# A change to a kernel

A Trainium2 kernel in Tile for eight cores. Each change is traced through the code before it is run; then its result is given, and at the end why.

## The inputs

From the reference program:

~~~python
kernel_name = 'mk_sandwich_d1_jaxref_r4_9863d5'
~~~

The reference program's inputs, by name, type and shape, before any split over the cores:

~~~text
L0_attn_hidden_states: bfloat16 [2, 2048, 1024]
L0_attn_w_qkv: bfloat16 [1536, 1024]
L0_attn_b_qkv: bfloat16 [1536]
L0_attn_w_dense: bfloat16 [1024, 1024]
L0_attn_b_dense: bfloat16 [1024]
L0_ffn_W_base: bfloat16 [1024, 1024]
L0_ffn_b_base: bfloat16 [1024]
L0_ffn_W_router: bfloat16 [8, 1024]
L0_ffn_A: bfloat16 [8, 16, 1024]
L0_ffn_B: bfloat16 [8, 1024, 16]
~~~

## The kernel

This version passes the check below. Parts that the changes do not touch are left out, as marked.

~~~python
import functools
import itertools
import numpy as np
import ml_dtypes
from concourse import mybir
import concourse.bass as bass
from concourse.masks import make_identity
ACT = mybir.ActivationFunctionType
ALU = mybir.AluOpType
F32 = mybir.dt.float32
BF = mybir.dt.bfloat16
ALL8 = ("core_a", "core_b", "hbm")
EPS = 1e-5
SM_SCALE = 1.0 / 32.0
PACE = 1.1, 0.8
WARM = 0.5
SAFE_LO, SAFE_HI = 1e-25, 1e25
def input_shard_spec():
    return {
        "L0_attn_hidden_states": ("core_a", None, None),
        "L0_attn_w_qkv": (None, ALL8),
        "L0_attn_w_dense": (None, ("core_a", "core_b")),
        "L0_ffn_W_base": (None, ALL8),
        "L0_ffn_W_router": (None, ALL8),
        "L0_ffn_A": (None, None, ALL8),
        "L0_ffn_B": (None, ALL8, None),
    }
def _rope_table():
    inv = (1.0 / 1000000.0 ** (np.arange(0, 32, 2, dtype=np.float32) / 32)).astype(np.float32)
    d = np.arange(128) % 32
    tab = np.zeros((4, 128, 2, 512), np.float32)
    for c in range(4):
        tok = ((4 * np.arange(8)[:, None] + c) * 64 + np.arange(64)[None, :]).reshape(-1).astype(np.float32)
        ang = (tok[None, :] * inv[d % 16][:, None]).astype(np.float32)
        tab[c, :, 0] = np.cos(ang)
        tab[c, :, 1] = np.where(d < 16, -1.0, 1.0)[:, None] * np.sin(ang)
    return tab.reshape(4, 128, 2, 4, 128).transpose(0, 1, 3, 2, 4).astype(ml_dtypes.bfloat16)
def _consts():
    t = np.zeros((128, 320), np.float32)
    for k in range(128):
        t[k, k] = 1.0
        t[k, 128 + (k ^ 16)] = 1.0
        t[k, 256 + k % 64 + 1 : 320] = -1e30
    return t.astype(ml_dtypes.bfloat16)
def _select():
    t = np.zeros((16, 8, 128), np.float32)
    for g in range(8):
        t[g, g] = 1.0
        t[8 + g, g] = 1.0
    return t.astype(ml_dtypes.bfloat16)
def kernel(tc, ins, outs):
    nc = tc.nc
    x_in = ins["L0_attn_hidden_states"]
    w_qkv, b_qkv = ins["L0_attn_w_qkv"], ins["L0_attn_b_qkv"]
    w_dense, b_dense = ins["L0_attn_w_dense"], ins["L0_attn_b_dense"]
    W_base, b_base = ins["L0_ffn_W_base"], ins["L0_ffn_b_base"]
    W_router, A_in, B_in = ins["L0_ffn_W_router"], ins["L0_ffn_A"], ins["L0_ffn_B"]
    out = outs[0]
    G = [list(range(8))]
    pid_sp = nc.sync.partition_id()
    pid_dv = nc.vector.partition_id()
    rope_dram = nc.inline_tensor(_rope_table(), name="rope_tab")
    const_dram = nc.inline_tensor(_consts(), name="const_tab")
    sel_dram = nc.inline_tensor(_select(), name="sel_tab")
    c_sp = nc.sync.snap(pid_sp % 4)
    c_dv = nc.vector.snap(pid_dv % 4)
    b4_sp = nc.sync.snap(pid_sp // 4 * 4)
    b4_dv = nc.vector.snap(pid_dv // 4 * 4)
    VG = nc.dram_tensor("vgather", [8, 9, 64, 264], BF)
    OB = [nc.dram_tensor("ogather%d" % t, [8, 128, 1024], BF) for t in range(4)]
    with (
        tc.tile_pool(name="const", bufs=1) as cst,
        tc.tile_pool(name="wts", bufs=1) as wts,
        tc.tile_pool(name="work", bufs=2) as wk,
        tc.tile_pool(name="pp", bufs=4) as ppool,
        tc.tile_pool(name="small", bufs=3) as sm,
        tc.tile_pool(name="psS", bufs=2, space=bass.MemoryType.PSUM) as psS,
        tc.tile_pool(name="psV", bufs=2, space=bass.MemoryType.PSUM) as psV,
        tc.tile_pool(name="psO", bufs=1, space=bass.MemoryType.PSUM) as psO,
    ):
        WKV = wts.tile([128, 8, 512], BF, name="WKV")
        WQ = wts.tile([128, 8, 1024], BF, name="WQ")
        WD = wts.tile([128, 8, 1024], BF, name="WD")
        WF = wts.tile([128, 8, 1288], BF, name="WF")
        KG = wts.tile([128, 72, 2, 64], BF, name="KG")
        KGv = KG[:].rearrange("p (r b) h k -> p r b (h k)", r=8)
        FL = wts.tile([128, 8, 16], BF, name="FL")
        shared = [WKV[:], WQ[:], WD[:], WF[:], KG[:], FL[:], VG[:]] + [o[:] for o in OB]
        with tc.collective(replica_groups=G, shared_outs=shared, sems=22) as cc:
            sems = list(cc.sems)
            def bcast(dst, src, pattern, *acq):
                s = sems.pop(0)
                inc = cc.remote_dma_broadcast_einops(dst, src, remote_sem=s, repeat=pattern)
                cc.wait_inc(s, inc, acquire=list(acq))
            warm_in = cst.tile([1, 8], F32, name="warm_in")
            ctab = cst.tile([128, 320], BF, name="ctab")
            ident, perm, cmask = ctab[:, 0:128], ctab[:, 128:256], ctab[:, 256:320]
            w_nat = wts.tile([96, 16, 128], BF, name="w_nat")
            wv = w_qkv[:, :].rearrange("(k e p) f -> p e k f", k=8, e=2)
            wnv = w_nat[:].rearrange("p (k e) f -> p e k f", e=2)
            nc.scalar.dma_start(out=wnv[:, 1], in_=wv[:, 1])
            nc.scalar.dma_start(out=ctab[:], in_=const_dram[:, :])
            nc.vector.memset(warm_in[:], 0.0)
            nc.scalar.activation(out=warm_in[:], in_=warm_in[:], func=ACT.Exp)
            xt = wts.tile([128, 4, 1024], BF, name="xt")
            xv = x_in[0].rearrange("(t jj c i) f -> c jj i t f", c=4, i=64, jj=2)
            def load_x(lo, hi):
                for jj in range(2):
                    nc.sync.dma_start(
                        out=xt[jj * 64 : jj * 64 + 64, lo:hi, :],
                        in_=xv[bass.ds(c_sp, 1), jj, :, lo:hi].rearrange("c i t f -> (c i) t f"),
                    )
            zero = cst.tile([64, 264], BF, name="zero")
            nc.gpsimd.memset(zero[:], 0.0)
# ... lines 115 to 117 left out
            brow = cst.tile([12, 128], BF, name="brow")
# ... lines 119 to 121 left out
            bv = cst.tile([1, 256], BF, name="bv")
# ... lines 123 to 126 left out
            ones1 = cst.tile([1, 128], BF, name="ones1")
            nc.gpsimd.memset(ones1[:], 1.0)
            onesb = cst.tile([128, 128], BF, name="onesb")
            nc.gpsimd.memset(onesb[:], 1.0)
            euler = cst.tile([128, 1], F32, name="euler")
            nc.gpsimd.memset(euler[:], float(np.e))
            mhalf = cst.tile([128, 1], F32, name="mhalf")
            nc.gpsimd.memset(mhalf[:], -0.5)
            iota8 = cst.tile([128, 8], F32, name="iota8")
# ... lines 136 to 138 left out
            def banks(*tags):
                turn = itertools.cycle(tags)
                def get(dt_, n):
                    tag = next(turn)
                    t_ = (psV if tag == "acc" else psO).tile([128, 512], F32, tag=tag, name="p_" + tag)
                    return t_[:].bitcast(dt_)[:, :n] if dt_ != F32 else t_[:, :n]
                get.skip = lambda: next(turn)
                return get
            bank_a, bank_b, bank_all = banks("oA"), banks("oB"), banks("oA", "oB", "acc", "acc")
            def stage(n):
                return wk.tile([128, 1288], BF, tag="stage", name="stage", bufs=3)[:, :n]
            order = tc.manual_schedule()
            order.__enter__()
            def warm(n, pool=psV, tag="acc"):
                ps = pool.tile([128, 512 if pool is psV else 1024], F32, tag=tag, name="warm")
                for _ in range(n):
                    nc.tensor.matmul(ps[:, 0:320], lhsT=ident, rhs=ctab[:], start=True, stop=True)
            ptw = [None, None]
            for e in (1, 0):
                ptw[e] = psS.tile([128, 1024], F32, tag="S", name="ptw")[:].bitcast(BF)[:, 0:1024]
# ... lines 159 to 173 left out
            rope = cst.tile([128, 4, 2, 128], BF, name="rope")
            def load_rope(lo, hi):
                nc.sync.dma_start(
                    out=rope[:, lo:hi], in_=rope_dram[bass.ds(c_sp, 1), :, lo:hi].rearrange("c p t s i -> (c p) t s i")
                )
            def behind(src_, *dsts):
                for dst in dsts:
                    nc.vector.tensor_scalar(out=dst, in0=src_, scalar1=0.0, scalar2=None, op0=ALU.mult)
# ... lines 182 to 184 left out
            biasT = cst.tile([128, 10], F32, name="biasT")
            pt = bank_a(BF, 1024)
            nc.tensor.transpose(pt[:, 0:12], brow[:], ident[0:12, 0:12])
            bsrc = pt[:, 0:12].rearrange("p (h s) -> p h s", h=2)
# ... lines 189 to 194 left out
            def rstd_of(mv):
                r = sm.tile([128, 1], F32, tag="rstd", name="rstd")
                ve = sm.tile([128, 1], F32, tag="ve", name="ve")
                nc.vector.tensor_scalar(out=ve[:], in0=mv[:, 1:2], scalar1=EPS, scalar2=None, op0=ALU.add)
                nc.gpsimd.tensor_tensor(out=r[:], in0=ve[:], in1=mhalf[:], op=ALU.pow)
                return r
            def stats():
                return sm.tile([128, 2, 6], F32, tag="st", name="st")
            def moments(st):
                mv = sm.tile([128, 2], F32, tag="mv", name="mv")
                nc.vector.bn_aggr(out=mv[:], in_=st[:].rearrange("p a b -> p (a b)"))
                return mv[:, 0:1], rstd_of(mv)
            def scaled(dst, src, mr):
                nc.vector.tensor_scalar(
                    out=dst, in0=src, scalar1=mr[0], scalar2=mr[1][:], op0=ALU.subtract, op1=ALU.mult
                )
            def half(n):
                return slice(n * 512, n * 512 + 512)
            def transposed(dst, src, pt, act=False):
                for n in range(2):
                    for k in range(4 * n, 4 * n + 4):
                        nc.tensor.transpose(pt[:, k * 128 : k * 128 + 128], src[:, k * 128 : k * 128 + 128], ident)
                    if act:
                        d = dst[:, 4 * n : 4 * n + 4].rearrange("p k c -> p (k c)")
                        if n == 0:
                            nc.scalar.copy(out=d, in_=pt[:, half(n)])
                        else:
                            nc.vector.tensor_copy(out=d, in_=pt[:, half(n)])
                if not act:
                    nc.vector.tensor_copy(out=dst.rearrange("p k c -> p (k c)"), in_=pt)
            class Rope:
                def __init__(self, dst3, ps, bias_cols, nblk, t, act):
                    self.dst3, self.ps, self.nblk, self.t = dst3, ps, nblk, t
                    self.qb = wk.tile([128, 512], BF, tag="qb", name="qb")[:, : 128 * nblk]
# ... lines 229 to 234 left out
                    else:
                        nc.vector.tensor_tensor(
                            out=self.blocks(self.qb),
                            in0=self.blocks(ps),
                            in1=bias_cols.unsqueeze(2).broadcast_to([128, nblk, 128]),
                            op=ALU.add,
                        )
                def blocks(self, a):
                    return a.rearrange("p (b t) -> p b t", b=self.nblk)
                def turn(self):
                    nblk = self.nblk
                    qs = wk.tile([128, 512], BF, tag="qs", name="qs", bufs=1)[:, : 128 * nblk]
                    nc.vector.stream_shuffle(out=qs, in_=self.qb, mask=[d ^ 16 for d in range(32)])
                    t1 = wk.tile([128, 512], BF, tag="t1", name="t1", bufs=1)[:, : 128 * nblk]
                    t2 = wk.tile([128, 512], BF, tag="t2", name="t2", bufs=1)[:, : 128 * nblk]
                    cos = rope[:, self.t, 0].unsqueeze(1).broadcast_to([128, nblk, 128])
                    sin = rope[:, self.t, 1].unsqueeze(1).broadcast_to([128, nblk, 128])
                    nc.vector.tensor_tensor(out=self.blocks(t1), in0=self.blocks(self.qb), in1=cos, op=ALU.mult)
                    nc.vector.tensor_tensor(out=self.blocks(t2), in0=self.blocks(qs), in1=sin, op=ALU.mult)
                    four = lambda a: a.rearrange("p (b j q) -> p b j q", b=nblk, j=2)
                    nc.vector.tensor_tensor(out=self.dst3, in0=four(t1), in1=four(t2), op=ALU.add)
            VGf = VG[:, :, :, :].rearrange("r b p f -> (r b) p f")
            src_dv, src_sp = [], []
# ... lines 258 to 264 left out
            row3 = nc.sync.snap((b4_sp + 3) * 9)
            sent, turned = set(), set()
            xnT, Kd, Vd = {}, {}, {}
            KX = wts.tile([128, 2, 2, 64], BF, name="KX")
            VX56 = wts.tile([128, 264], BF, name="VX56")
            VX7 = wts.tile([128, 264], BF, name="VX7")
            def norm_stats(t):
                st = stats()
                for n in range(2):
                    nc.vector.bn_stats(out=st[:, n, :], in_=xt[:, t, half(n)])
                return moments(st)
            def norm_scale(t, mr):
                xn = wk.tile([128, 1024], BF, tag="xnx", name="xnx", bufs=1)
                scaled(xn[:], xt[:, t, :], mr)
                return xn
            def norm_turn(t, xn, ps, act=False):
                xT = wts.tile([128, 8, 128], BF, name="xnT%d" % t)
                transposed(xT[:], xn[:], ps(BF, 1024), act)
                xnT[t] = xT
            def piece(t, ps, act=False):
                xT = xnT[t]
                bank = ps(F32, 512)
                for h in range(2):
                    for k in range(8):
                        nc.tensor.matmul(
                            bank[:, h * 128 : h * 128 + 128],
                            lhsT=WKV[:, k, h * 128 : h * 128 + 128],
                            rhs=xT[:, k, :],
                            start=(k == 0),
                            stop=(k == 7),
                        )
                    yield 0.53
                kown = wk.tile([128, 2, 2, 64], BF, tag="kown", name="kown")
                kdst3 = kown[:].rearrange("p j h q -> p h j q")
                if act:
                    turn = Rope(kdst3, bank[:, 0:256], biasT[:, 8:10], 2, t, act)
                vps = ps(F32, 256) if act else bank[:, 256:512]
                for k in range(8):
                    nc.tensor.matmul(vps, lhsT=xT[:, k, :], rhs=WKV[:, k, 256:512], start=(k == 0), stop=False)
                    if k == 3:
                        if act:
                            turn.turn()
                        yield 0.53
                nc.tensor.matmul(vps, lhsT=ones1[:], rhs=bv[:], start=False, stop=True)
                yield 0.6
                if not act:
                    turn = Rope(kdst3, bank[:, 0:256], biasT[:, 8:10], 2, t, act)
                kdst = KGv[:, :, 1 + 2 * t : 3 + 2 * t, :].rearrange("p r b f -> p r (b f)")
                ksend = lambda: bcast(kdst, kown[:].rearrange("p j h q -> p (j h q)"), "R p f -> S p R f", kdst)
                if act:
                    ksend()
                vown = wk.tile([128, 8, 33], BF, tag="vown", name="vown")
                nc.gpsimd.memset(vown[:, :, 32:33], 1.0)
                vsrc = vps.rearrange("p (k d) -> p k d", k=8)
                if act:
                    nc.scalar.copy(out=vown[:, :, 0:32], in_=vsrc)
                else:
                    nc.vector.tensor_copy(out=vown[:, :, 0:32], in_=vsrc)
                vdst = VG[:, 1 + 2 * t : 3 + 2 * t, :, :].rearrange("r b p f -> r (b p) f")
                if not act:
                    turn.turn()
                    ksend()
                bcast(vdst, vown[:].rearrange("p k d -> p (k d)"), "R p f -> S R p f", vdst)
                sent.add(t)
                return kown
            def gather_k(t):
                kd = wts.tile([128, 2, 2, 4, 64], BF, name="Kd%d" % t)
                for r in range(4):
                    nc.vector.tensor_copy(out=kd[:, :, :, r, :], in_=KG[:, bass.ds(src_dv[r] + 2 * t, 2)])
                for i in range(2):
                    Kd[2 * t + i] = kd[:, i]
                if t < 2:
                    nc.vector.tensor_copy(
                        out=KX[:, :, t, :],
                        in_=KG[:, bass.ds((b4_dv + 3) * 9 + 2 + 2 * t, 1)].rearrange("p b h k -> p (b h) k"),
                    )
            def gather_v(t):
                vd = wts.tile([128, 2, 2, 264], BF, name="Vd%d" % t)
# ... lines 343 to 355 left out
            bd_b = cst.tile([128, 1024], BF, name="bd_b")
            bb_b = cst.tile([128, 1024], BF, name="bb_b")
            nat = {}
            def load_tail():
                wd_nat = nat["wd_nat"] = wts.tile([128, 8, 2, 64], BF, name="wd_nat")
# ... lines 361 to 366 left out
                wb_nat = nat["wb_nat"] = wts.tile([128, 8, 128], BF, name="wb_nat")
                nc.sync.dma_start(out=wb_nat[:], in_=W_base[:, :].rearrange("(n p) d -> p n d", p=128))
                a_nat = nat["a_nat"] = wts.tile([128, 128], BF, name="a_nat")
                nc.sync.dma_start(out=a_nat[:], in_=A_in[:, :, :].rearrange("e r d -> (e r) d"))
                r_nat = nat["r_nat"] = wts.tile([8, 128], BF, name="r_nat")
                nc.sync.dma_start(out=r_nat[:], in_=W_router[:, :])
                bb_nat = nat["bb_nat"] = wts.tile([128, 8, 16], BF, name="bb_nat")
# ... lines 374 to 376 left out
            def tail_weights(ps):
                wd_nat, wb_nat, a_nat, r_nat, bb_nat = (nat[k] for k in ("wd_nat", "wb_nat", "a_nat", "r_nat", "bb_nat"))
                md = stage(1024)
                pt = ps(BF, 1024)
                for n in range(8):
                    nc.tensor.transpose(
                        pt[:, n * 128 : n * 128 + 128], wd_nat[:, n].rearrange("p k d -> p (k d)"), ident
                    )
                nc.vector.tensor_copy(out=md, in_=pt)
                yield 0.5
                bcast(WD[:], md, "R p f -> S p R f", WD[:])
                yield ("gap", 1)
                mf = stage(1288)
                pt = ps(BF, 1024)
                for n in range(8):
                    nc.tensor.transpose(pt[:, n * 128 : n * 128 + 128], wb_nat[:, n], ident)
                nc.vector.tensor_copy(out=mf[:, 0:1024], in_=pt)
                yield 0.5
                pt = ps(BF, 1024)
                nc.tensor.transpose(pt[:, 0:128], a_nat[:], ident)
                nc.tensor.transpose(pt[:, 128:136], r_nat[:], ident[0:8, 0:8])
                nc.tensor.transpose(pt[:, 136:264], bb_nat[:].rearrange("p e r -> p (e r)"), ident)
                nc.vector.tensor_copy(out=mf[:, 1024:1288], in_=pt[:, 0:264])
                yield 0.2
                bcast(WF[:], mf, "R p f -> S p R f", WF[:])
            QT = [wts.tile([128, 2, 2, 4, 64], BF, name="QT%d" % t) for t in range(4)]
            def project_half(t, h, ps, act=False):
                bank = ps(F32, 512)
                for blk in range(4):
                    c0 = (h * 4 + blk) * 128
                    for k in range(8):
                        nc.tensor.matmul(
                            bank[:, blk * 128 : blk * 128 + 128],
                            lhsT=WQ[:, k, c0 : c0 + 128],
                            rhs=xnT[t][:, k, :],
                            start=(k == 0),
                            stop=(k == 7),
                        )
                    yield 0.53
                turn = Rope(QT[t][:, :, h].rearrange("p j b q -> p b j q"), bank, biasT[:, 4 * h : 4 * h + 4], 4, t, act)
                turn.turn()
                turned.add((t, h))
            PX = [wts.tile([128, 1024], BF, name="PX%d" % u) for u in range(2)]
            REC = wts.tile([128, 16, 8], F32, name="REC")
            ctxT = {}
            def attention(slots, maxima=None):
                todo = []
                step = 0
                def flush(upto):
                    while todo and todo[0][0] <= upto:
                        todo.pop(0)[1]()
                for j in slots:
                    t, jj = j // 2, j % 2
                    if jj == 0:
                        ctxT[t] = wk.tile([128, 8, 128], BF, tag="ctxT", name="ctxT", bufs=4)
                    yield ("slot", j)
                    mrow = maxima(j) if maxima is not None else None
                    for u in range(2):
# ... lines 435 to 441 left out
                        for n, tl in enumerate(tiles):
                            if tl == "x6" and mrow is None:
                                part = (PX[u][64:128], VX56[64:128])
                            else:
# ... lines 446 to 462 left out
            def scores(j, u, tl, mrow):
                t, jj = j // 2, j % 2
                q = QT[t]
                S = psS.tile([128, 1024], F32, tag="S", name="S")
                krows = slice(0, 128)
                if mrow is None:
                    n = int(max(WARM - spent[0], 0.0) * 1950)
                    for lo in range(0, n, 512):
                        m = min(n - lo, 512)
                        nc.tensor.matmul(S[:, 0:m], lhsT=ident, rhs=WKV[:, 0, 0:m], start=True, stop=True)
                    spent[0] = max(spent[0] - WARM, 0.0)
                if mrow is not None and tl == "x" and j == 5:
                    krows = slice(0, 64)
                elif tl == "x6":
                    krows = slice(64, 128)
                last = mrow is None
                for h in range(2):
                    for bk in range(2):
# ... lines 481 to 483 left out
                        rhs = q[rows, jj, h].rearrange("p b q -> p (b q)")
                        if tl == "x" and j == 5 or tl == "x6":
                            mine = slice(64, 128) if tl == "x6" else slice(0, 64)
                            nc.tensor.matmul(o[mine], lhsT=KX[rows, h, 0, :], rhs=rhs, start=True, stop=last)
# ... lines 488 to 509 left out
                if mrow is not None:
                    nc.vector.tensor_scalar(
                        out=S[krows, :], in0=S[krows, :], scalar1=2000.0, scalar2=None, op0=ALU.min
                    )
                if tl == "x" and j == 5 and mrow is None:
                    P = PX[u]
                elif tl == (j, 0):
                    P = ppool.tile([128, 1024], BF, tag="Pd", name="Pd", bufs=2)
                else:
                    P = ppool.tile([128, 1024], BF, tag="P", name="P")
                nc.scalar.activation(out=P[krows, :], in_=S[krows, :], func=ACT.Exp, scale=SM_SCALE)
                if tl == (j, 0):
# ... lines 522 to 529 left out
                    )
                if tl == "x" and j == 5:
                    return P[0:64], VX56[0:64]
                if tl == "x6":
# ... lines 534 to 537 left out
            class Group:
                def __init__(self, j, u, count):
                    self.j, self.u, self.count, self.n = j, u, count, 0
                    self.bank = None
                def weigh(self, P, V):
                    if self.bank is None:
                        self.bank = psV.tile([128, 512], F32, tag="acc", name="acc")
                        self.acc = self.bank[:, 0:264].rearrange("p (g d) -> p g d", g=8)
                    for h in range(2):
                        for bk in range(2):
                            kv = 4 * h + 2 * self.u + bk
                            for p in range(2):
                                c0 = bk * 512 + h * 256 + p * 128
                                nc.tensor.matmul(
                                    self.acc[:, h * 4 + bk * 2 + p, :],
                                    lhsT=P[:, c0 : c0 + 128],
                                    rhs=V[:, kv * 33 : kv * 33 + 33],
                                    start=(self.n == 0 and h == 0 and bk == 0 and p == 0),
                                    stop=(self.n == self.count - 1),
                                    skip_group_check=True,
                                )
                    self.n += 1
                def normalise(self):
                    rec = REC[:, 2 * self.j + self.u, :].unsqueeze(2)
                    nc.vector.reciprocal(out=rec, in_=self.acc[:, :, 32:33])
                    self.cn = wk.tile([128, 8, 32], BF, tag="cn", name="cn")
                    nc.vector.tensor_tensor(
                        out=self.cn[:], in0=self.acc[:, :, 0:32], in1=rec.broadcast_to([128, 8, 32]), op=ALU.mult
                    )
                def transpose(self):
                    t, jj = self.j // 2, self.j % 2
                    pt = self.bank[:, 264:392].bitcast(BF)
                    cf = self.cn[:].rearrange("p g d -> p (g d)")
                    for h in range(2):
                        nc.tensor.transpose(pt[:, h * 128 : h * 128 + 128], cf[:, h * 128 : h * 128 + 128], ident)
                    dst = ctxT[t][:].rearrange("p (h u e) t -> p u h e t", h=2, u=2)[:, self.u]
                    nc.vector.tensor_copy(
                        out=dst[:, :, :, jj * 64 : jj * 64 + 64], in_=pt.rearrange("p (h e q) -> p h e q", h=2, e=2)
                    )
                    done.add((self.j, self.u))
            done, SEL, spent = set(), [None], [0.0]
            def row_maxima(j):
                t, jj = j // 2, j % 2
                out_ = []
                for u in range(2):
                    mneg = sm.tile([128, 8], F32, tag="mneg", name="mneg")
                    for bk in range(2):
                        rows = slice(32 * (2 * u + bk), 32 * (2 * u + bk) + 32)
                        for h in range(2):
                            for p in range(2):
                                g = bk * 4 + h * 2 + p
                                lq = QT[t][rows, jj, h, 2 * p : 2 * p + 2, :].rearrange("p e q -> p (e q)")
                                S = psS.tile([128, 1024], F32, tag="S", name="S")
# ... lines 591 to 600 left out
                                m2 = sm.tile([128, 2], F32, tag="m2", name="m2")
# ... lines 602 to 604 left out
                                if j >= 5:
                                    n0, vm = {5: (1, VMX[:, 0:64]), 6: (1, VMX[:, 64:128]), 7: (2, VMX[:, 128:256])}[j]
                                    o = bank_a(F32, 64 * n0)
                                    rk = KX[rows, h, 0:n0, :].rearrange("p n k -> p (n k)")
                                    nc.tensor.matmul(o, lhsT=lq, rhs=rk, start=True, stop=False)
# ... lines 610 to 615 left out
                    mhl = sm.tile([128, 16], BF, tag="mhl", name="mhl")
# ... lines 617 to 620 left out
                    mT = sm.tile([16, 128], BF, tag="mT", name="mT")
# ... lines 622 to 624 left out
            def route(hp):
                lg = sm.tile([128, 136], F32, tag="lg", name="lg", bufs=2)
                nc.vector.tensor_copy(out=lg[:], in_=hp)
                mx = sm.tile([128, 8], F32, tag="mx", name="mx")
                ix = sm.tile([128, 8], mybir.dt.uint32, tag="ix", name="ix")
                nc.vector.max_with_indices(mx[:], ix[:], lg[:, 128:136])
                df = sm.tile([128, 1], F32, tag="df", name="df")
                nc.vector.tensor_tensor(out=df[:], in0=mx[:, 1:2], in1=mx[:, 0:1], op=ALU.subtract)
                ee = sm.tile([128, 1], F32, tag="ee", name="ee")
                nc.gpsimd.tensor_tensor(out=ee[:], in0=euler[:], in1=df[:], op=ALU.pow)
                ixf = sm.tile([128, 2], F32, tag="ixf", name="ixf")
                nc.vector.tensor_copy(out=ixf[:], in_=ix[:, 0:2])
                yield ("gap", 2)
                ep = sm.tile([128, 1], F32, tag="ep", name="ep")
                nc.vector.tensor_scalar(out=ep[:], in0=ee[:], scalar1=1.0, scalar2=0.5, op0=ALU.add, op1=ALU.mult)
                ww = sm.tile([128, 2], F32, tag="ww", name="ww")
                nc.vector.reciprocal(out=ww[:, 0:1], in_=ep[:])
                nc.vector.tensor_tensor(out=ww[:, 1:2], in0=ww[:, 0:1], in1=ee[:], op=ALU.mult)
                g1 = sm.tile([128, 8], F32, tag="g1", name="g1")
                g2 = sm.tile([128, 8], F32, tag="g2", name="g2")
                for g, n in ((g1, 0), (g2, 1)):
# ... lines 646 to 648 left out
                    )
                nc.vector.tensor_tensor(out=g1[:], in0=g1[:], in1=g2[:], op=ALU.add)
                hw = sm.tile([128, 128], BF, tag="hw", name="hw", bufs=2)
                nc.vector.tensor_tensor(
# ... lines 653 to 658 left out
            def post(t, fin, ps_):
                y = wk.tile([128, 1024], BF, tag="y", name="y")
                st = stats()
                for n in range(2):
                    ps = ps_(F32, 512)
                    for k in range(8):
                        nc.tensor.matmul(ps, lhsT=ctxT[t][:, k, :], rhs=WD[:, k, half(n)], start=(k == 0), stop=(k == 7))
                        if k % 2:
                            yield 0.53
                    nc.vector.tensor_tensor(out=y[:, half(n)], in0=ps, in1=bd_b[:, half(n)], op=ALU.add)
                    nc.vector.bn_stats(out=st[:, n, :], in_=y[:, half(n)])
                    yield ("gap", n)
                mr = moments(st)
                yield ("gap", 2)
                yn = wk.tile([128, 1024], BF, tag="yn", name="yn")
                scaled(yn[:], y[:], mr)
                x1 = wk.tile([128, 1024], BF, tag="x1", name="x1")
                nc.vector.tensor_tensor(out=x1[:], in0=yn[:], in1=xt[:, t, :], op=ALU.add)
                yield ("gap", 1)
                st = stats()
                for n in range(2):
                    nc.vector.bn_stats(out=st[:, n, :], in_=x1[:, half(n)])
                mr = moments(st)
                yield ("gap", 3)
                xn = wk.tile([128, 1024], BF, tag="xn", name="xn")
                scaled(xn[:], x1[:], mr)
                yield ("gap", 2)
                xT = wk.tile([128, 8, 128], BF, tag="x1T", name="x1T")
                transposed(xT[:], xn[:], ps_(BF, 1024))
                yield 0.5
                yield ("gap", 2)
                hp = ps_(F32, 136)
                for k in range(8):
# ... lines 692 to 695 left out
                y2 = wk.tile([128, 1024], BF, tag="y", name="y")
                st = stats()
                for n in range(2):
                    ps = ps_(F32, 512)
                    for k in range(8):
                        nc.tensor.matmul(ps, lhsT=xT[:, k, :], rhs=WF[:, k, half(n)], start=(k == 0), stop=False)
                        if k % 2:
                            yield 0.53
                        if n == 0 and k == 5:
                            hw = run(gate)
                    if n == 0:
                        yield ("hold", 1)
                        pt = ps_(BF, 128)
                        nc.tensor.transpose(pt, hw[:], ident)
                        hwT = sm.tile([128, 128], BF, tag="hwT", name="hwT", bufs=2)
                        nc.vector.tensor_copy(out=hwT[:], in_=pt)
                        ps_.skip()
                        yield ("hold", 2)
                    nc.tensor.matmul(ps, lhsT=hwT[:], rhs=WF[:, 4 * n : 4 * n + 4, 1160:1288], start=False, stop=True)
                    nc.vector.tensor_tensor(out=y2[:, half(n)], in0=ps, in1=bb_b[:, half(n)], op=ALU.add)
                    nc.vector.bn_stats(out=st[:, n, :], in_=y2[:, half(n)])
                    yield 0.27
                yield ("gap", 1)
                mr = moments(st)
                yield ("gap", 2)
                yn = wk.tile([128, 1024], BF, tag="yn", name="yn")
                scaled(yn[:], y2[:], mr)
                fin.append(wk.tile([128, 1024], BF, tag="fin", name="fin", bufs=1))
                nc.vector.tensor_tensor(out=fin[0][:], in0=yn[:], in1=x1[:], op=ALU.add)
            early_dense = []
            def dense_part(u):
                for n in range(2):
                    for k in range(8):
                        if k // 2 % 2 == u:
                            nc.tensor.matmul(
                                early_dense[n], lhsT=ctxT[3][:, k, :], rhs=WD[:, k, half(n)], start=(k == 0), stop=False
                            )
                        if k % 4 == 3 - 2 * (1 - u):
                            yield 0.53
                    if u == 1:
                        nc.tensor.matmul(early_dense[n], lhsT=ones1[:], rhs=bd_b[0:1, half(n)], start=False, stop=True)
            def start_dense(ps):
                while any(th.parts for th in threads[:-1]) or not {(6, 0), (6, 1), (7, 0)} <= done:
                    yield ("gap", 1)
                early_dense.extend(ps(F32, 512) for n in range(2))
                yield from dense_part(0)
            def post_last(t, fin, between):
                ps_all = banks("acc", "acc")
                def shift_of(mr):
                    b = sm.tile([128, 1], F32, tag="shift", name="shift")
                    nc.vector.tensor_scalar(
                        out=b[:], in0=mr[0], scalar1=mr[1][:], scalar2=-1.0, op0=ALU.mult, op1=ALU.mult
                    )
                    return b
                st = stats()
                if not early_dense:
                    S = psS.tile([128, 1024], F32, tag="S", name="S")
                    early_dense.extend(S[:, half(n)] for n in range(2))
                    run(dense_part(0))
                D = early_dense
                run(dense_part(1))
                for n in range(2):
                    nc.vector.bn_stats(out=st[:, n, :], in_=D[n])
                yield 1.9
                warm(14)
                mr = moments(st)
                z = wk.tile([128, 1024], BF, tag="y", name="y")
                st = stats()
                for n in range(2):
                    nc.vector.scalar_tensor_tensor(
                        out=z[:, half(n)], in0=D[n], scalar=mr[1][:], in1=xt[:, t, half(n)], op0=ALU.mult, op1=ALU.add
                    )
                    nc.vector.bn_stats(out=st[:, n, :], in_=z[:, half(n)])
                b1 = shift_of(mr)
                mr = moments(st)
                warm(14)
                yield 1.9
                xn = wk.tile([128, 1024], BF, tag="xn", name="xn")
                for n in range(2):
                    scaled(xn[:, half(n)], z[:, half(n)], mr)
                xT = wk.tile([128, 8, 128], BF, tag="x1T", name="x1T")
                transposed(xT[:], xn[:], ps_all(BF, 1024), act=True)
                hp = ps_all(F32, 136)
                for k in range(8):
                    nc.tensor.matmul(hp, lhsT=xT[:, k, :], rhs=WF[:, k, 1024:1160], start=(k == 0), stop=(k == 7))
                S = psS.tile([128, 1024], F32, tag="S", name="S")
                for n in range(2):
                    for k in range(8):
                        nc.tensor.matmul(S[:, half(n)], lhsT=xT[:, k, :], rhs=WF[:, k, half(n)], start=(k == 0), stop=False)
                    nc.tensor.matmul(S[:, half(n)], lhsT=ones1[:], rhs=bb_b[0:1, half(n)], start=False, stop=False)
                hw = yield from route(hp)
                x1 = wk.tile([128, 1024], BF, tag="x1", name="x1")
                nc.vector.tensor_scalar(out=x1[:], in0=z[:], scalar1=b1[:], scalar2=None, op0=ALU.add)
                between()
                pt = ps_all(BF, 128)
                nc.tensor.transpose(pt, hw[:], ident)
                hwT = sm.tile([128, 128], BF, tag="hwT", name="hwT", bufs=2)
                nc.vector.tensor_copy(out=hwT[:], in_=pt)
                st = stats()
                for n in range(2):
                    nc.tensor.matmul(
                        S[:, half(n)], lhsT=hwT[:], rhs=WF[:, 4 * n : 4 * n + 4, 1160:1288], start=False, stop=True
                    )
                    nc.vector.bn_stats(out=st[:, n, :], in_=S[:, half(n)])
                mr = moments(st)
                b2 = shift_of(mr)
                yn = wk.tile([128, 1024], BF, tag="yn", name="yn")
                f = wk.tile([128, 1024], BF, tag="fin", name="fin", bufs=1)
                nc.scalar.activation(
                    out=yn[:, half(1)], in_=S[:, half(1)], func=ACT.Identity, scale=mr[1][:], bias=b2[:]
                )
                nc.vector.scalar_tensor_tensor(
                    out=yn[:, half(0)], in0=S[:, half(0)], scalar=mr[1][:], in1=x1[:, half(0)], op0=ALU.mult, op1=ALU.add
                )
                nc.vector.tensor_scalar(out=f[:, half(0)], in0=yn[:, half(0)], scalar1=b2[:], scalar2=None, op0=ALU.add)
                nc.vector.tensor_tensor(out=f[:, half(1)], in0=yn[:, half(1)], in1=x1[:, half(1)], op=ALU.add)
                fin.append(f)
            def store(t):
                for b in range(2):
                    ov = out[b].rearrange("(j c i) f -> j c i f", c=4, i=64)
                    for jj in range(2):
                        nc.sync.dma_start(
                            out=ov[2 * t + jj], in_=OB[t][4 * b : 4 * b + 4, jj * 64 : jj * 64 + 64, :]
                        )
            def finish(t, ps):
                while "weights" not in sent or not {(2 * t + jj, u) for jj in range(2) for u in range(2)} <= done:
                    yield ("gap", 1)
                yield ("gap", 1)
                fin = []
                yield from post(t, fin, ps)
                bcast(OB[t][:, :, :], fin[0][:], "R p f -> S R p f", OB[t][:, :, :], *((WQ[:],) if t == 2 else ()))
                store(t)
            def finish_last(t, between):
                fin = []
                yield from post_last(t, fin, between)
                for n in range(2):
                    bcast(WQ[:, :, half(n)], fin[0][:, half(n)], "R p f -> S p R f", WQ[:, :, half(n)])
                for n in range(2):
                    for b in range(2):
                        ov = out[b].rearrange("(j c i) f -> j c i f", c=4, i=64)
                        for jj in range(2):
                            (nc.sync if jj else nc.scalar).dma_start(
                                out=ov[2 * t + jj, :, :, half(n)].rearrange("c i f -> i c f"),
                                in_=WQ[jj * 64 : jj * 64 + 64, 4 * b : 4 * b + 4, half(n)],
                            )
            def drain(g):
                for _ in g:
                    pass
            class Thread:
                def __init__(self, *parts):
                    self.parts, self.sleep, self.hold = list(parts), 0, False
                def advance(self):
                    while self.parts:
                        try:
                            got = next(self.parts[0])
                        except StopIteration:
                            self.parts.pop(0)
                            self.hold = False
                            continue
                        if isinstance(got, tuple):
                            self.sleep = got[1]
                            self.hold = got[0] == "hold"
                            return None
                        self.hold = True
                        return got
                    self.sleep = 1 << 30
                    return None
            def gathers():
                for t in (1, 2, 3):
                    while t not in sent:
                        yield ("gap", 1)
                    gather_v(t)
                    yield ("gap", 8)
                    gather_k(t)
                    yield ("gap", 0)
            def run(g):
                while True:
                    try:
                        next(g)
                    except StopIteration as stop:
                        return stop.value
            def turned_norm(t, xn, ps):
                norm_turn(t, xn, ps)
                yield 0.5
            def rest_of_projections(ps):
                weights = tail_weights(ps)
                yield from project_half(1, 0, ps)
                yield from project_half(1, 1, ps)
                yield from turned_norm(2, xn2, ps)
                xn3 = norm_scale(3, norm_stats(3))
                yield from next_part(weights)
                yield from piece(2, ps)
                yield from turned_norm(3, xn3, ps)
                yield from project_half(2, 0, ps)
                yield from piece(3, ps)
                yield from project_half(2, 1, ps)
                yield from next_part(weights)
                yield from project_half(3, 0, ps)
                yield from project_half(3, 1, ps)
                sent.add("weights")
            def next_part(g):
                for got in g:
                    if isinstance(got, tuple):
                        return
                    yield got
            warm(12, psS, "S")
            norm_turn(0, norm_scale(0, norm_stats(0)), bank_all, True)
            warm(6, psS, "S")
            kown0 = run(piece(0, bank_all, True))
            behind(kown0[0:1, 0, 0, 0:1], xt[0:1, 2, 0:1], xt[64:65, 2, 0:1], rope[0:1, 2, 0, 0:1])
            load_x(2, 4)
            load_rope(2, 4)
            gather_v(0)
            load_tail()
            xn1 = norm_scale(1, norm_stats(1))
            warm(6, psS, "S")
            run(project_half(0, 0, bank_all, True))
            norm_turn(1, xn1, bank_all, True)
            run(project_half(0, 1, bank_all, True))
            gather_k(0)
            run(piece(1, bank_all, True))
            warm(8, psS, "S")
            xn2 = norm_scale(2, norm_stats(2))
            bank_ab = banks("oA", "oB")
            threads = [
                Thread(gathers()),
                Thread(rest_of_projections(bank_ab)),
                Thread(finish(0, bank_ab)),
                Thread(finish(1, bank_ab)),
                Thread(finish(2, bank_ab)),
                Thread(start_dense(bank_ab)),
            ]
            def advance_all(credit, steps=1):
                for th in threads:
                    th.sleep -= steps
                for th in threads:
                    if holder[0] not in (None, th) and th is not threads[0]:
                        continue
                    while credit > 0 and th.sleep <= 0:
                        cost = th.advance()
                        if th is not threads[0]:
                            holder[0] = th if th.hold else None
                        if cost is None:
                            break
                        credit -= cost
                        spent[0] = min(spent[0] + cost, 2 * WARM)
                return credit
            credit, holder = 0.0, [None]
            for got in attention(range(8)):
                if got is not None:
                    need = 3 if got[1] == 5 else got[1] // 2
                    while got[1] not in Kd or not {(need, 0), (need, 1)} <= turned:
                        advance_all(0.6)
                    continue
                pace = 2 * PACE["weights" in sent]
                credit = advance_all(min(credit, 0.0) + pace, 2)
            def check_range():
                rr = sm.tile([128, 2], F32, tag="rr", name="rr")
                recf = REC[:].rearrange("p n g -> p (n g)")
                nc.vector.tensor_reduce(out=rr[:, 0:1], in_=recf, axis=mybir.AxisListType.X, op=ALU.min)
                nc.vector.tensor_reduce(out=rr[:, 1:2], in_=recf, axis=mybir.AxisListType.X, op=ALU.max)
                bad = sm.tile([128, 2], BF, tag="bad", name="bad")
                nc.vector.tensor_scalar(
                    out=bad[:, 0:1], in0=rr[:, 0:1], scalar1=SAFE_LO, scalar2=0.0, op0=ALU.is_ge, op1=ALU.is_equal
                )
                nc.vector.tensor_scalar(
                    out=bad[:, 1:2], in0=rr[:, 1:2], scalar1=SAFE_HI, scalar2=0.0, op0=ALU.is_le, op1=ALU.is_equal
                )
                fps = bank_a(F32, 2)
                nc.tensor.matmul(fps, lhsT=onesb[:], rhs=bad[:], start=True, stop=True)
                fl = sm.tile([128, 16], BF, tag="fl", name="fl")
                nc.gpsimd.memset(fl[:], 0.0)
                nc.vector.tensor_copy(out=fl[:, 0:2], in_=fps)
                bcast(FL[:], fl[:], "R p f -> S p R f", FL[:])
            def read_flag():
                fsum = sm.tile([128, 1], F32, tag="fsum", name="fsum")
                nc.vector.tensor_reduce(
                    out=fsum[:], in_=FL[:].rearrange("p r f -> p (r f)"), axis=mybir.AxisListType.X, op=ALU.add
                )
                flag = sm.tile([128, 1], mybir.dt.int32, tag="flag", name="flag")
                nc.vector.tensor_copy(out=flag[:], in_=fsum[:])
                return flag
            last = finish_last(3, check_range)
            if not early_dense:
                threads[-1].parts.clear()
            else:
                while threads[-1].parts:
                    threads[-1].advance()
            rest = True
            while last is not None or rest:
                if last is not None:
                    try:
                        next(last)
                    except StopIteration:
                        last = None
                rest = any(th.parts for th in threads[:-1])
                for _ in range(3 * rest):
                    advance_all(0.6)
            flag = read_flag()
            order.__exit__(None, None, None)
            unsafe = nc.values_load(flag[0:1, 0:1], min_val=0, max_val=4096)
            with tc.If(unsafe > 0):
                SEL[0] = stage(1024)[0:16, :].rearrange("p (g m) -> p g m", g=8)
                nc.sync.dma_start(out=SEL[0], in_=sel_dram[:, :, :])
                VMa, VMb = stage(1024)[0:1, :], stage(1288)[0:1, :]
                VM = [(VMa, VMb)[i // 4][:, (i % 4) * 256 : (i % 4) * 256 + 256] for i in range(8)]
                VMX = VMb[:, 1024:1280]
                for i in range(8):
                    pt = bank_a(BF, 256)
                    for a in range(2):
                        nc.tensor.transpose(pt[0:1, a * 128 : a * 128 + 128], Vd[i][:, a, 32:33], ident)
                    nc.vector.tensor_scalar(
                        out=VM[i], in0=pt[0:1, :], scalar1=-1.0, scalar2=1e30, op0=ALU.add, op1=ALU.mult
                    )
                pt = bank_a(BF, 256)
                for n, vx in enumerate((VX56, VX7)):
                    nc.tensor.transpose(pt[0:1, n * 128 : n * 128 + 128], vx[:, 32:33], ident)
                nc.vector.tensor_scalar(
                    out=VMX, in0=pt[0:1, :], scalar1=-1.0, scalar2=1e30, op0=ALU.add, op1=ALU.mult
                )
                again, total = sems.pop(0), 0
                for t in range(4):
                    drain(attention((2 * t, 2 * t + 1), row_maxima))
                    fin = []
                    drain(post(t, fin, bank_ab))
                    total += cc.remote_dma_broadcast_einops(
                        OB[t][:, :, :], fin[0][:], remote_sem=again, repeat="R p f -> S R p f"
                    )
                cc.wait_inc(again, total, acquire=[o[:] for o in OB])
                for t in range(4):
                    store(t)
~~~

## The check

Each version is built for the chip and then run in the instruction-level simulator with its race detector on. The run must end, and the outputs must be finite and agree with the reference within bounds. A version can fail by a data race, a semaphore race, a deadlock, NaN or inf, wrong values, a read of memory that it has not written, or a refusal by the build. The simulator fills memory that was never written with NaN and refuses most reads of bytes that still belong to an earlier tile. Tile gives a tile its slot at its first write; tiles of one tag take their slots in the order in which the code first writes them, while other ready work may be reordered; a deadlock over slots is found when the kernel is built.

## Change 1, to the kernel above

~~~diff
--- before.py
+++ after.py
@@ -12,8 +12,8 @@
 ALL8 = ("core_a", "core_b", "hbm")
 EPS = 1e-5
 SM_SCALE = 1.0 / 32.0
-PACE = 1.1, 0.8
-WARM = 0.5
+PACE = 0.48
+WARM = 0.3
 SAFE_LO, SAFE_HI = 1e-25, 1e25
 def input_shard_spec():
     return {
@@ -828,6 +828,8 @@
             def finish_last(t, between):
                 fin = []
                 yield from post_last(t, fin, between)
+                while any(th.parts for th in threads[:-1]):
+                    yield 0.0
                 for n in range(2):
                     bcast(WQ[:, :, half(n)], fin[0][:, half(n)], "R p f -> S p R f", WQ[:, :, half(n)])
                 for n in range(2):
@@ -877,7 +879,7 @@
             def turned_norm(t, xn, ps):
                 norm_turn(t, xn, ps)
                 yield 0.5
-            def rest_of_projections(ps):
+            def projections(ps):
                 weights = tail_weights(ps)
                 yield from project_half(1, 0, ps)
                 yield from project_half(1, 1, ps)
@@ -885,14 +887,17 @@
                 xn3 = norm_scale(3, norm_stats(3))
                 yield from next_part(weights)
                 yield from piece(2, ps)
+                yield from project_half(2, 0, ps)
                 yield from turned_norm(3, xn3, ps)
-                yield from project_half(2, 0, ps)
+                yield from next_part(weights)
+                sent.add("weights")
+                yield from project_half(2, 1, ps)
+            def more_projections(ps):
                 yield from piece(3, ps)
-                yield from project_half(2, 1, ps)
-                yield from next_part(weights)
-                yield from project_half(3, 0, ps)
-                yield from project_half(3, 1, ps)
-                sent.add("weights")
+                yield ("gap", 0)
+                for h in range(2):
+                    yield from project_half(3, h, ps)
+                    yield ("gap", 0)
             def next_part(g):
                 for got in g:
                     if isinstance(got, tuple):
@@ -919,8 +924,9 @@
             bank_ab = banks("oA", "oB")
             threads = [
                 Thread(gathers()),
-                Thread(rest_of_projections(bank_ab)),
+                Thread(projections(bank_ab)),
                 Thread(finish(0, bank_ab)),
+                Thread(more_projections(bank_ab)),
                 Thread(finish(1, bank_ab)),
                 Thread(finish(2, bank_ab)),
                 Thread(start_dense(bank_ab)),
@@ -931,7 +937,7 @@
                 for th in threads:
                     if holder[0] not in (None, th) and th is not threads[0]:
                         continue
-                    while credit > 0 and th.sleep <= 0:
+                    while credit > 0.25 and th.sleep <= 0:
                         cost = th.advance()
                         if th is not threads[0]:
                             holder[0] = th if th.hold else None
@@ -947,8 +953,7 @@
                     while got[1] not in Kd or not {(need, 0), (need, 1)} <= turned:
                         advance_all(0.6)
                     continue
-                pace = 2 * PACE["weights" in sent]
-                credit = advance_all(min(credit, 0.0) + pace, 2)
+                credit = advance_all(min(credit, 0.53) + 2 * PACE, 2)
             def check_range():
                 rr = sm.tile([128, 2], F32, tag="rr", name="rr")
                 recf = REC[:].rearrange("p n g -> p (n g)")
@@ -961,7 +966,7 @@
                 nc.vector.tensor_scalar(
                     out=bad[:, 1:2], in0=rr[:, 1:2], scalar1=SAFE_HI, scalar2=0.0, op0=ALU.is_le, op1=ALU.is_equal
                 )
-                fps = bank_a(F32, 2)
+                fps = banks("acc")(F32, 2)
                 nc.tensor.matmul(fps, lhsT=onesb[:], rhs=bad[:], start=True, stop=True)
                 fl = sm.tile([128, 16], BF, tag="fl", name="fl")
                 nc.gpsimd.memset(fl[:], 0.0)
~~~

### Trace

1. The diff, hunk by hunk.
- `PACE`/`WARM` become `0.48` and `0.3`: credit per attention step, and filler columns in the S banks.
- `finish_last` spins on `yield 0.0` until `threads[:-1]` are empty, between `post_last` and the WQ broadcasts. It touches `f` (tag `fin`) and WQ.
- `rest_of_projections` is split into `projections` and `more_projections`. `sent.add("weights")` moves ahead of `project_half(2, 1)`, `piece(3)` and `project_half(3, h)`. It touches banks oA/oB, WQ, QT and KG/VG.
- The thread list gains one entry, after `finish(0)`.
- The `advance_all` threshold becomes 0.25, and the carried credit is capped at 0.53.
- `check_range` takes its PSUM from tag `acc` instead of oA.

2. PACE and WARM. `PACE` is now a scalar, and its only printed use is `2 * PACE`; the index `PACE["weights" in sent]` is gone. For `WARM`, `n = int(max(0.3 - spent, 0) * 1950)` is at most 585, so the filler runs as a 512-column chunk and a 73-column chunk. Each is written as `S[:, 0:m]` from offset 0, so it stays within one bank. It reads `WKV[:, 0, 0:m]`, which has 512 columns. The filler closes.

3. Does `more_projections` start before `xnT[3]` exists? `projections` yields only numbers, because `next_part` swallows the tuples. `Thread.hold` therefore stays True and `holder[0]` is that thread until it ends. All other threads except gathers hit `continue`. `projections` is first after gathers, so it takes the holder on the first affordable call. `turned_norm(3, xn3, ps)` is inside it, so `piece(3)` finds `xnT[3]`. `xn3` uses tag `xnx` with `bufs=1`; its first write follows the transposes of `xn2`. Closed.

4. Are the weights complete when `"weights"` is added? The first `next_part(weights)` runs to `yield ("gap", 1)`, after `bcast(WD[:], ...)`. The second runs to the end, after `bcast(WF[:], ...)`. The add comes next, so `finish(0)` reads WD and WF only after their `wait_inc`. Closed.

5. Can a slot lack its inputs? Slot 4 needs `turned` (2,0) and (2,1), both in `projections`. Slot 5 has `need = 3`, so it loops over `advance_all(0.6)` until (3,0) and (3,1) are turned. 0.6 exceeds 0.25, so every call can run one chunk. Kd[6] follows `piece(3)` through gathers. `finish(0)` can hold the banks only for bounded stretches. No endless loop in the generation of code.

6. oA and oB have one buffer each. `more_projections` lets go only at `("gap", 0)`, after a `Rope` has consumed its bank. `piece` without `act` takes one bank, and its last printed PSUM read, the vown copy, precedes its end. `post` releases with "gap" only after the reads of its printed banks; across its open bank it uses "hold". Closed for the printed lines.

7. `banks("acc")(F32, 2)` returns a psV tile. In `post_last` the `acc` sequence is pt for xT, hp, fps, pt for hwT. With two buffers, fps takes xT's bank, which both copies have read, and the last pt takes hp's, which `route` copies to `lg` first. The matmul writes 2 fp32 columns with start=True. Legal, closed.

8. WQ is overwritten by peers in `finish_last`. Does every peer finish reading it first? `finish(2)` waits for `done` of slots 4 and 5, and slot 5 needs `turned` (3,*), so the WQ matmuls precede its dense work on TensorE. The Trainium skill's TensorE page says matmuls complete in program order. Its broadcast carries `acquire` of `WQ[:]`. The new spin places the WQ broadcasts after it. The order over WQ closes.

9. What is alive during the spin? `post_last` ends with `f = wk.tile(..., tag="fin", bufs=1)`, writes both halves and appends it. Its only reader is `bcast(WQ[:, :, half(n)], fin[0][:, half(n)], ...)`, now after the spin. `post` ends with `fin.append(wk.tile(..., tag="fin", bufs=1))` and writes that tile on VectorE. If `finish(2)` ends during the spin, its `fin` is first written while the sole slot belongs to `f`. The slot is freed by the WQ broadcast, which the spin places after `finish(2)`'s broadcast, and that broadcast reads the tile waiting for the slot. That is a cycle. Before the change, `f` was broadcast directly after `post_last` with no yield between.

10. Is `finish(2)` still alive when `post_last` ends? `post_last` printed yields are 1.9, 1.9 and the gap of `route`. Each is followed by three `advance_all(0.6)`, about nine calls, each running one 0.53 chunk or counting down one sleep.
The Kd windows suggest about eight tiles per u in slots 6 and 7. With one yield per two tiles (as `2 * PACE` and `steps` 2 suggest; the body of `attention` is left out), that is about 17 yields. `done` of (5,1) arrives a few yields into slot 6, leaving about 14 or 15.

11. Demand of `finish(2)` at 0.96 per yield: the first dense loop has 8 chunks, about 5 yields. The gaps 1, 2, 1, 3, 2, 2 cost about 7. The second loop has 8 chunks and two holds, about 7. The closing gaps 1 and 2 cost 2. The total is about 20 to 22 yields, because carried credit is capped at 0.53 and a sleeping gap spends none. Before the change the pace was 1.6, so the dense loops took far fewer yields.
About 6 yields remain, worth 10 to 13 single-step calls, against nine. `finish(1)` comes earlier in the list and takes credit first, which worsens this.

12. Could the total work simply be exhausted? Projections, pieces, norms and weights sum to about 19.3 and three posts to about 29, so 48 against some 52 of credit for about 54 yields. The sum fits, but `finish(2)` cannot start before slot 5 is done, so its sleeps decide. If it ended in time, the spin would be empty and `f` safe.

13. Rest of the tail: `start_dense` polls `threads[:-1]`, which still excludes only itself. If it never starts, `early_dense` is empty and `post_last` takes an S tile. The count of broadcasts is unchanged, so the 22 semaphores still suffice. No fault there.

14. Weighing: the other hunks close. The one serious fault is the single `fin` slot held by `f` across the spin while `finish(2)` must write its own `fin`. It is certain if the spin runs even once, and the pacing estimate leans that way, though it depends on left-out lines of `attention` and `route`. The forecast is a slot deadlock found at the build, with a moderate chance that the threads end in time and the version passes.

Verdict before the run: it deadlocks (chance of passing: 40 in 100).

### Result

The version deadlocked.

~~~text
concourse.bass_interp.DeadlockException: Deadlock detected!
Tile fin_3376 (needed by I-3377, InstTensorTensor from kernel.py::724) is waiting for a slot of tag 'fin' (without tag= or offset=, a tile's tag is its name) of pool 'work' (bufs=1); all of that tag's slots are held by fin_3309.
If the tiles on a line above must be live at the same time, raise bufs= for their tag or give some of them another tag.
Core 0, ins I-3378, InstRemoteDMABroadcastHostgenTriggerAnt from kernel.py::93 deadlocked waiting for instruction I-3377, InstTensorTensor from kernel.py::724 to complete in instruction I-3378
Core 0, ins I-3379, InstRemoteWaitInc from kernel.py::94 deadlocked waiting for instruction I-3378, InstRemoteDMABroadcastHostgenTriggerAnt from kernel.py::93 to complete in instruction I-3379
Core 0, ins I-3380, InstDMACopy from kernel.py::817 deadlocked waiting for instruction I-3379, InstRemoteWaitInc from kernel.py::94 to complete in instruction I-3380
Core 0, ins I-3380, InstDMACopy from kernel.py::817 deadlocked waiting for instruction I-3378, InstRemoteDMABroadcastHostgenTriggerAnt from kernel.py::93 to complete in instruction I-3380
Core 0, ins I-3381, InstDMACopy from kernel.py::817 deadlocked waiting for instruction I-3379, InstRemoteWaitInc from kernel.py::94 to complete in instruction I-3381
Core 0, ins I-3381, InstDMACopy from kernel.py::817 deadlocked waiting for instruction I-3378, InstRemoteDMABroadcastHostgenTriggerAnt from kernel.py::93 to complete in instruction I-3381
Core 0, ins I-3381, InstDMACopy from kernel.py::817 deadlocked waiting for instruction I-3380, InstDMACopy from kernel.py::817 to start in instruction I-3381
~~~

## Trying a fix

Step 9 found this fault. `fin_3376` is `finish(2)`'s tile, written by I-3377 at line 724 and sent by I-3378; `fin_3309` is `f` of `post_last`. The repair must give `f` another slot while the spin stays; `stage`, whose printed users are already sent, has one.

~~~diff
--- before.py
+++ after.py
@@ -801,5 +801,5 @@
                 b2 = shift_of(mr)
                 yn = wk.tile([128, 1024], BF, tag="yn", name="yn")
-                f = wk.tile([128, 1024], BF, tag="fin", name="fin", bufs=1)
+                f = stage(1024)
                 nc.scalar.activation(
                     out=yn[:, half(1)], in_=S[:, half(1)], func=ACT.Identity, scale=mr[1][:], bias=b2[:]
~~~

With `f` in a `stage` slot, `finish(2)` can write its `fin` during the spin and the WQ broadcasts still follow it. No space is added. The tiles `md` and `mf` are sent by then, and the three `stage` tiles of the `If` come after `f` is sent, so the tag's three buffers suffice on the printed lines. The risk left is a second fault behind the deadlock, such as a race over WQ; it weighs little. Chance of passing: 86 in 100.

The patched version passed the check.

The pass confirms that with `f` out of tag `fin` the order of instructions can be built, with the spin and the rest of the change kept. It does not test the other hunks alone, and the patched version was not run on a chip. The patch cures the fault and gives up no part of the change; `f` now shares the three buffers of `stage`. Raising `bufs=` for `fin` in both places would be another mend only if SBUF had the space for a second slot.

## Why change 1 failed

Tile frees a slot only after the last use of the tile in it, and the scheduled order fixes which uses come first. Where the order is pinned, as by `manual_schedule` here, a read that frees a slot must therefore not be placed in its engine's order behind the write that waits for that slot, or behind an instruction that depends on that write. In the earlier kernel no yield stood between the writes of `f` and its broadcasts, so no `finish` thread could put its own `fin` tile between them.

On a chip. The build stops while the instructions are being ordered, so no program exists and nothing reaches a chip.

The trace in hindsight. Step 9 decided it: `f` held in the only `fin` slot across the spin. Step 11's "a sleeping gap spends none" is true of the sleeping thread alone: after a "gap" the holder is free and `advance_all` goes on to other threads, which may spend the credit; the cap of 0.53 stands. Step 12's "If it ended in time, the spin would be empty" was the open doubt; the result settles that a `post` was still unfinished. Which `finish` it was is not printed; `finish(2)` is likely, but the section on the fix states it too firmly. Steps 10 to 12 rest on the left-out body of `attention`, and their yield totals are estimates. Step 7's list of `acc` tiles leaves out those of the two `warm(14)` calls, which come before it; its conclusion about the banks stands. Step 8 and the second half of step 13 found no further fault, and the patched version agrees in the simulator.

To carry over. When a yield is inserted between a tile's first write and the use that frees its slot, list every other coroutine that can run there and check whether the tiles of the same tag that it writes still find a free slot. With `bufs=1` one such tile is enough to block; with more buffers, count the tiles that are live at once.
